# A change to a kernel

A Trainium2 kernel in raw Bass. Each change is traced through the code before it is run; then its result is given, and at the end why.

## The inputs

The reference program's inputs, by name, type and shape:

~~~text
x: float32 [4, 256, 128]
ctx_1024: float32 [4, 256, 128]
fside_1xSxS2_0: float32 [1, 256, 256]
fside_SxS2_0: float32 [256, 256]
mask_Bx1xSxS2_ik1: int32 [4, 1, 256, 256]
mask_BxS2_bk0: bool [4, 256]
g_xattn: float32 [4]
g_ffn: float32 [4]
L0_xattn_adj: float32 [256, 256]
L0_xattn_Wq: float32 [128, 128]
L0_xattn_bq: float32 [128]
L0_xattn_Wk: float32 [128, 128]
L0_xattn_bk: float32 [128]
L0_xattn_Wv: float32 [128, 128]
L0_xattn_bv: float32 [128]
L0_xattn_Wo: float32 [128, 128]
L0_xattn_bo: float32 [128]
L0_ffn_weight: float32 [128, 128]
L0_ffn_bias: float32 [128]
L1_xattn_in_proj_w: float32 [384, 128]
L1_xattn_in_proj_b: float32 [384]
L1_xattn_out_proj_w: float32 [128, 128]
L1_xattn_out_proj_b: float32 [128]
L1_ffn_w_r1: float32 [128, 32]
L1_ffn_b_r1: float32 [32]
L1_ffn_w_r2: float32 [32, 8]
L1_ffn_b_r2: float32 [8]
L1_ffn_w_h1: float32 [128, 32]
L1_ffn_b_h1: float32 [32]
L1_ffn_w_h2: float32 [32, 1]
L1_ffn_b_h2: float32 [1]
L1_ffn_expert_w1: float32 [8, 256, 64]
L1_ffn_expert_b1: float32 [8, 64]
L1_ffn_expert_w2: float32 [8, 64, 384]
L1_ffn_expert_b2: float32 [8, 384]
L1_ffn_w_s1: float32 [256, 64]
L1_ffn_b_s1: float32 [64]
L1_ffn_w_s2: float32 [64, 384]
L1_ffn_b_s2: float32 [384]
L1_ffn_shared_weight: float32 []
L1_ffn_w_f1: float32 [128, 256]
L1_ffn_b_f1: float32 [256]
L1_ffn_w_f2: float32 [256, 128]
L1_ffn_b_f2: float32 [128]
L1_ffn_integration_weight: float32 [128]
L1_ffn_mu: float32 [128]
L2_xattn_Wq: float32 [128, 128]
L2_xattn_bq: float32 [128]
L2_xattn_Wk: float32 [128, 128]
L2_xattn_bk: float32 [128]
L2_xattn_Wv: float32 [128, 128]
L2_xattn_bv: float32 [128]
L2_xattn_Wo: float32 [128, 128]
L2_xattn_bo: float32 [128]
L2_ffn_w_gate: int32 [384, 128]
L2_ffn_w_up: int32 [384, 128]
L2_ffn_w_down: int32 [128, 384]
L3_xattn_Wq: float32 [128, 512]
L3_xattn_Wkv: float32 [128, 1024]
L3_xattn_Wout: float32 [512, 128]
L3_xattn_gm: float32 [128]
L3_xattn_bm: float32 [128]
L3_xattn_gl: float32 [128]
L3_xattn_bl: float32 [128]
L3_ffn_w_gate: float32 [128, 8]
L3_ffn_c_fc: float32 [8, 128, 384]
L3_ffn_c_proj: float32 [8, 192, 128]
~~~

## The kernel

This version passes the check below. Parts that the changes do not touch are left out, as marked.

~~~python
from contextlib import ExitStack
import concourse.bass as bass
from concourse import mybir
P = 128
B, S, D = 4, 256, 128
TOK = B * S
NT = TOK // P
TPB = S // P
NC = TOK // 512
H16, DH = 16, 8
PAD = 32
HG = P // PAD
# ... lines 13 to 23 left out
EPS = 1e-5
# ... lines 25 to 28 left out
UNITS = 64
# ... lines 30 to 77 left out
COL, NCOL = columns()
EDGES = [0, COL["wk1"][0], COL["wr1"][0], COL["wq3"][0], COL["wg"][0], NCOL]
CI, _at = {}, 0
for _n, _w in [("bk0", 1), ("bk1", 1), ("bk2", 1), ("bq0", 1), ("bq1", 1), ("bq2", 1),
               ("bv0", 4), ("bv1", 4), ("bv2", 4), ("br1", 1),
               ("bh1", 1), ("bh2", 1), ("be1", 5), ("bf1", 2), ("bf2", 1), ("iw", 1), ("mu", 1),
# ... lines 84 to 89 stand in the diff
        def sb(name, shape, dt=F32):
            return stack.enter_context(nc.sbuf_tensor(name, shape, dt))
        def sem(name):
            return stack.enter_context(nc.semaphore(name))
        bank = [stack.enter_context(nc.psum_tensor(f"bank{i}", [P, 512], F32)) for i in range(8)]
        W = sb("W", [P, NCOL])
        X = sb("X", [P, NT, D])
        XN = sb("XN", [P, NT, D])
        XT = sb("XT", [P, TOK])
        CT = sb("CT", [P, TOK])
        ADJ = sb("ADJ", [P, 3, TPB, S])
        PADW = sb("PADW", [P, B * S // 4], I32)
# ... lines 102 to 104 left out
        ARENA = sb("ARENA", [P, 20480])
        RING = sb("RING", [P, 13, 512])
        small = sb("small", [P, 848])
        NMX = sb("NMX", [P, 2 * UNITS])
        SUMS = sb("SUMS", [P, 2 * UNITS])
        def w(name, a=0, b=None, rows=P, row0=0):
            at, width = COL[name]
            return W[row0:row0 + rows, at + a:at + (width if b is None else b)]
        def col(name, i=0, rows=P):
            at = COL["cols"][0] + CI[name][0] + i
            return W[0:rows, at:at + 1]
        ident = w("ident")
# ... lines 117 to 120 left out
        BQS = small[:, 8:11]
        NANQ, NANB = small[:, 20:28], small[:, 28:32]
        STAT = small[:, 32:80].rearrange("p (t s) -> p t s", t=NT)
        MV = small[:, 80:96].rearrange("p (t s) -> p t s", t=NT)
        RSTD = small[:, 96:104]
        VE = small[:, 104:112]
        HALF = small[:, 112:120]
# ... lines 128 to 144 left out
        TOTS = small[:, 636:700].rearrange("p (t e) -> p t e", t=NT)
        IWH = small[:, 536:537]
        BH2H = small[:, 535:536]
        QS = ARENA[:, 0:8192].bitcast(BF16).rearrange("p (h t) -> p h t", h=H16)
        KS = ARENA[:, 8192:12288].bitcast(BF16).rearrange("p (j t) -> p j t", j=H16 // 2)
# ... lines 150 to 155 stand in the diff
        KT3 = ARENA[:, 4096:12288].rearrange("p (g b k) -> p g b k", g=4, b=B)
        V3 = ARENA[:, 12288:20480].rearrange("p (b t f) -> p b t f", b=B, t=4)
        OTR = XT[:, 0:2 * S].rearrange("p (s q) -> p s q", s=2)
        OTN = XN[:, :, :].rearrange("p t d -> p (t d)").rearrange("p (g q) -> p g q", g=4)
        CX = RING[:, 8:10, :].rearrange("p a (t d) -> p (a t) d", d=D)
        XQ = ARENA[:, 17664:18176].bitcast(BF16)
        W8Q = ARENA[:, 18176:18240].bitcast(BF16)
        HIDR = ARENA[:, 0:5120].rearrange("p (e t) -> p e t", e=5)
        WE2P = ARENA[:, 5120:5120 + (NE + 1) * 3 * D].rearrange("p (e f) -> p e f", e=NE + 1)
        NERR = ARENA[:, 8576:9600]
        VEL = ARENA[:, 9600:10624]
        GACC = ARENA[:, 10624:11648]
        BACC = ARENA[:, 11648:12672]
# ... lines 169 to 172 left out
        WBF = small[:, 540:572].bitcast(BF16).rearrange("p (t e) -> p t e", t=NT)
# ... lines 174 to 194 left out
        s_ld = [sem(f"s_ld{i}") for i in range(len(EDGES) - 1)]
        s_ldx = sem("s_ldx")
        s_ldc = sem("s_ldc")
        s_ldcx = sem("s_ldcx")
        s_ldm = sem("s_ldm")
        s_ldw = sem("s_ldw")
# ... lines 201 to 207 stand in the diff
        s_rstd = sem("s_rstd")
# ... lines 209 to 220 stand in the diff
        s_rs = sem("s_rs")
        s_s = sem("s_s")
        s_max = sem("s_max")
        s_exp = sem("s_exp")
        s_t = sem("s_t")
        s_te, s_to = sem("s_te"), sem("s_to")
# ... lines 227 to 243 left out
        s_int = sem("s_int")
        s_win = sem("s_win")
        s_fw = sem("s_fw")
        scratch = [nc.dram_tensor(f"scratch{i}", (H16 * 6 * DH, TOK), BF16, kind="Internal").ap() for i in range(6)]
        block = stack.enter_context(nc.Block())
        class Ring:
            def __init__(self, banks, full, empty, full0=0, empty0=0):
                self.banks, self.full, self.empty, self.n = banks, full, empty, 0
                self.full0, self.empty0 = full0, empty0
            def fill(self, eng):
                k = len(self.banks)
                if self.n >= k:
                    eng.wait_ge(self.empty, self.empty0 + self.n - k + 1)
                self.n += 1
                return bank[self.banks[(self.n - 1) % k]]
            def take(self, eng):
                self.n += 1
                eng.wait_ge(self.full, self.full0 + self.n)
# ... lines 262 to 268 stand in the diff
                    k = self.n - 2
                    eng.wait_ge(self.empty, k // NE * (NE + 1) + k % NE + 1)
                self.n += 1
                return bank[self.banks[(self.n - 1) % 2]]
        def weight_ring():
            return WeightRing((4, 5), s_fw, s_t1)
        def half(c):
            return slice(c * 512, (c + 1) * 512)
        @block.sync
        def _(sp):
            sp.dma_start(X[:, :, :], x_in).then_inc(s_ldx, 16)
            sp.dma_start(W[:, 0:EDGES[1]], w_in[:, 0:EDGES[1]]).then_inc(s_ld[0], 16)
            sp.dma_start(CT[:, :], ctxT_in).then_inc(s_ldc, 16)
# ... lines 282 to 314 stand in the diff
                sp.dma_start(out[:, t, :], X[:, t, :]).then_inc(s_out, 16)
            sp.wait_ge(s_out, 16 * NT)
        @block.gpsimd
        def _(pool):
            n_link, n_ln = [0], [0]
            def link(ins):
# ... lines 321 to 330 stand in the diff
                for b in range(B):
                    for q in range(TPB):
                        if a == 0:
                            i = b * TPB + q
                            link(nc.gpsimd.tensor_scalar(ADJM[:, b, q, :], ADJM[:, b, q, :], NANQ[:, i:i + 1], None,
                                                         ALU.add))
                        elif a == 2:
                            link(nc.gpsimd.tensor_scalar(ADJM[:, b, q, :], PADM[:, b, :], -BIG, NANB[:, b:b + 1],
                                                         ALU.mult, ALU.add))
                        else:
                            link(nc.gpsimd.tensor_scalar(ADJM[:, b, q, :], PADM[:, b, :], -BIG, None, ALU.mult))
                        nc.gpsimd.tensor_tensor(ADJM[:, b, q, :], ADJM[:, b, q, :], ADJ[:, a, q, :],
                                                ALU.add).then_inc(s_adjm, 1)
            def clear():
                link(nc.gpsimd.memset(ARENA[:, 0:8192], 0.0))
# ... lines 346 to 369 stand in the diff
                nc.gpsimd.memset(XNF, 0.0).then_inc(s_pad, 1)
                pool.wait_ge(s_ld[2], 16)
                link(nc.gpsimd.memset(WE2P, 0.0))
                pairs = w("we2").rearrange("p (j f) -> p j f", f=3 * D)
# ... lines 374 to 376 left out
                for u in range(FU):
# ... lines 378 to 380 left out
                    for acc, term, s_term, s_sum in ((sum1, SP_OF(u), s_t1, s_a1), (GACC, term2, s_t2, s_a2)):
                        pool.wait_ge(s_term, u + 1)
                        if e == 0:
                            nc.gpsimd.tensor_copy(acc[:, half(c)], term).then_inc(s_sum, 1)
                        else:
                            pool.wait_ge(s_sum, u)
# ... lines 387 to 428 stand in the diff
                                             bias=col("bm"), scale=col("gm")).then_inc(s_ea, 1)
                    for m in range(8):
                        g, c = m // 2, m % 2
                        nc.scalar.activation(KT3[:, g, 2 * c:2 * c + 2, 0:S],
                                             ra.take(act)[:, :].rearrange("p (b k) -> p b k", b=2),
                                             ACT.Copy).then_inc(s_ea, 1)
                    for t in range(NT):
                        nc.scalar.activation(V3[:, t // 2, t % 2, :], ra.take(act)[:, :],
                                             ACT.Copy).then_inc(s_ea, 1)
                    for c in range(NC):
                        nc.scalar.activation(XT[:, half(c)], ra.take(act)[:, :], ACT.Identity,
                                             bias=col("bl"), scale=col("gl")).then_inc(s_ea, 1)
                    for m in range(8):
                        g, c = m // 2, m % 2
                        nc.scalar.activation(KT3[:, g, 2 * c:2 * c + 2, S:2 * S],
                                             ra.take(act)[:, :].rearrange("p (b k) -> p b k", b=2),
                                             ACT.Copy).then_inc(s_ea, 1)
                    for t in range(NT):
                        nc.scalar.activation(V3[:, t // 2, 2 + t % 2, :], ra.take(act)[:, :],
                                             ACT.Copy).then_inc(s_ea, 1)
                    for m in range(8):
                        g, c = m // 2, m % 2
                        nc.scalar.activation(QT3[:, g, half(c)], ra.take(act)[:, :], ACT.Copy,
                                             scale=float(DH8) ** 0.5).then_inc(s_ea, 1)
                for t in range(UNITS + 9):
                    if t < UNITS:
# ... lines 455 to 461 left out
                        else:
                            for q in range(2):
                                nc.scalar.activation(P_OF(n)[:, q * S:(q + 1) * S], S_OF(n)[:, q, :], ACT.Exp,
                                                     bias=NMX[:, 2 * t + q:2 * t + q + 1], scale=-1.0,
# ... lines 466 to 468 left out
                    if 0 <= u < UNITS and u % 2 == 0:
                        n = base + u
                        act.wait_ge(s_t, n + 1)
                        if u >= 6:
                            act.wait_ge(s_fa, PV_AT[a] + (u - 6) // 4 + 1)
                        nc.scalar.activation(PT_OF(n), bank[2 + n % 2][:, :], ACT.Copy).then_inc(s_te, 1)
                    if t >= 8 and (t - 8) % 4 == 0 and (t - 8) // 4 < UNITS // 4:
                        g = (t - 8) // 4
                        G = base // 4 + g
                        src = ra.take(act)
                        if g >= 2:
                            act.wait_ge(s_eb, OUT_AT[a][g - 2])
                        nc.scalar.activation(OTR[:, G % 2, :], src[:, 0:S], ACT.Copy).then_inc(s_ea, 1)
            act.wait_ge(s_ld[0], 16)
# ... lines 483 to 490 left out
            act.wait_ge(s_ld[1], 16)
# ... lines 492 to 494 left out
            act.wait_ge(s_ld[2], 16)
# ... lines 496 to 506 left out
            def hidden(c, pairs):
                for j in pairs:
                    rows = P if j < 4 else HID1
                    nc.scalar.activation(HIDR[0:rows, j, half(c)], r3.take(act)[0:rows, :], ACT.Gelu,
                                         bias=col("be1", j, rows=rows)).then_inc(s_ea, 1)
            def refine(c):
                for j, (name, i, rows) in enumerate((("bh1", 0, 32), ("bf1", 0, P), ("bf1", 1, P))):
                    nc.scalar.activation(HIDR[0:rows, j, half(c)], r3.take(act)[0:rows, :], ACT.Gelu,
                                         bias=col(name, i, rows=rows)).then_inc(s_ea, 1)
            def halting(c):
                nc.scalar.activation(HIDR[:, 3, half(c)], r3.take(act)[:, :], ACT.Tanh, bias=BH2H,
                                     scale=0.5).then_inc(s_ea, 1)
                nc.scalar.activation(HIDR[:, 4, half(c)], r3.take(act)[:, :], ACT.Identity,
                                     bias=col("bf2")).then_inc(s_ea, 1)
# ... lines 521 to 526 left out
            for i in range(FU // 3):
                p, g = divmod(i, 3)
                for u in range(3 * i, 3 * i + 3):
                    act.wait_ge(s_ex, u + 1)
                    nc.scalar.activation(SP_OF(u), SP_OF(u), ACT.Ln, bias=1.0).then_inc(s_lin, 1)
# ... lines 532 to 537 left out
                for u in range(3 * i, 3 * i + 3):
                    e = u % (NE + 1)
                    src = r3.take(act)
                    if u >= 8:
                        act.wait_ge(s_a2, u - 7)
                    nc.scalar.activation(GT_OF(u), src[:, :], ACT.Tanh, bias=BE2H[:, 3 * e + 2:3 * e + 3],
                                         scale=0.5).then_inc(s_ea, 1)
                    if p >= NC:
                        nc.scalar.activation(AT_OF(u), r3.take(act)[:, :], ACT.Tanh, bias=BE2H[:, 3 * e:3 * e + 1],
                                             scale=0.5).then_inc(s_ea, 1)
# ... lines 548 to 556 left out
            act.wait_ge(s_ld[3], 16)
# ... lines 558 to 561 left out
            for h in range(3):
                for c in range(NC):
                    nc.scalar.activation(SG[:, h, half(c)], ra.take(act)[:, :], ACT.Silu).then_inc(s_ea, 1)
# ... lines 565 to 569 left out
            empty_xt()
            act.wait_ge(s_log, 2)
            for t in range(NT):
                nc.scalar.activation(EXPL[:, t, :], LOG[:, t, :], ACT.Exp, bias=NML[:, t:t + 1]).then_inc(s_el, 1)
            for e in range(NE):
                for c in range(NC):
                    for j in range(2):
                        k = (e * NC + c) * 2 + j
                        src = ra.take(act)
                        if k >= 2:
                            act.wait_ge(s_ed, HU_AT + k - 1)
# ... lines 581 to 587 stand in the diff
                for i, (lhsT, rhs) in enumerate(terms):
                    m = lhsT.shape[-1]
# ... lines 590 to 611 stand in the diff
                            t = 4 * c + i
                            mm = nc.tensor.matmul(bk[:, i * D:(i + 1) * D], CT[:, t * P:(t + 1) * P], w(f"wv{a}"),
                                                  start=True, stop=True)
# ... lines 615 to 627 stand in the diff
                        src = CT if part == 0 else XT
                        turn(CX if part == 0 else XN)
                        pe.wait_ge(s_ea, ra.n)
                        for m in range(8):
                            g, c = m // 2, m % 2
                            product(ra, [(w("wk3", g * P, (g + 1) * P), src[:, half(c)])], s_fa)
                        for t in range(NT):
                            product(ra, [(src[:, t * P:(t + 1) * P], w("wv3"))], s_fa)
                    for m in range(8):
                        g, c = m // 2, m % 2
                        product(ra, [(w("wq3", g * P, (g + 1) * P), XT[:, half(c)])], s_fa)
                pe.wait_ge(s_ea, ra.n)
                if rd.n:
                    pe.wait_ge(s_ed, rd.n)
                otr_at = {}
                for t in range(UNITS + 11):
                    if t < UNITS:
# ... lines 645 to 647 left out
                            pe.wait_ge(s_exp if three else s_max, 2 * n - 2)
                        bk = bank[n % 2]
                        if three:
                            h2, qt = j % 2, j // 2
                            mm = nc.tensor.matmul(bk[:, :],
# ... lines 653 to 660 stand in the diff
                                                      QS[:, h, b * S + q * P:b * S + (q + 1) * P],
                                                      KS[:, h // 2, b * S:(b + 1) * S], start=True, stop=True)
                        mm.then_inc(s_s, 1)
                    u = t - 3
                    if 0 <= u < UNITS:
# ... lines 666 to 669 left out
                        bk = bank[2 + n % 2]
                        for kt in range(4 if three else 2):
                            for q in range(1 if three else 2):
                                o = kt * P if three else kt * S + q * P
                                i = kt * P if three else q * S + kt * P
                                mm = nc.tensor.transpose(bk[:, o:o + P], P_OF(n)[:, i:i + P], ident)
                        mm.then_inc(s_t, 1)
                    if t >= 7 and (t - 7) % 4 == 0 and (t - 7) // 4 < UNITS // 4:
# ... lines 678 to 682 left out
                        bk = ra.fill(pe)
                        if three:
                            for qt in range(2):
                                for kt in range(4):
                                    for h2 in range(2):
                                        pt = PT_OF(base + 4 * G + 2 * qt + h2)
                                        mm = nc.tensor.matmul(bk[64 * h2:64 * h2 + 64, qt * P:(qt + 1) * P],
# ... lines 690 to 692 left out
                        else:
                            for kt in range(2):
                                for j in range(4):
                                    f = DH * (4 * g + j)
                                    mm = nc.tensor.matmul(bk[PAD * j:PAD * j + PAD, 0:S],
# ... lines 698 to 700 left out
                        mm.then_inc(s_fa, 1)
                        otr_at[G] = ra.n
                    if t >= 10 and (t - 10) % 4 == 0 and (t - 10) // 4 < UNITS // 4:
                        G = (t - 10) // 4
                        bk = rb.fill(pe)
# ... lines 706 to 708 left out
                        for j in range(8 if not three else 4):
# ... lines 710 to 712 left out
                            mm = nc.tensor.matmul(bk[m * h2:m * h2 + m, qt * P:(qt + 1) * P],
                                                  SUMS[:, i:i + 1].to_broadcast([P, m]),
                                                  ident, start=True, stop=True)
                        mm.then_inc(s_fb, 1)
                    if t >= 24 and (t - 24) % 16 == 0:
                        b = (t - 24) // 16
                        pe.wait_ge(s_eb, rb.n)
# ... lines 720 to 725 left out
            pe.wait_ge(s_ld[0], 16)
# ... lines 727 to 835 left out
            for t in range(NT):
                if t == 4:
                    pe.wait_ge(s_int, 4)
                bk = rb.fill(pe)
                nc.tensor.transpose(bk[:, 0:P], INT1[:, t * P:(t + 1) * P], ident).then_inc(s_fb, 1)
            if LAST < 5:
                return
            pe.wait_ge(s_ld[3], 16)
# ... lines 844 to 853 left out
            pe.wait_ge(s_ed, rd.n)
# ... lines 855 to 861 left out
            pe.wait_ge(s_ld[4], 16)
            turn(XN)
            pe.wait_ge(s_ea, ra.n)
            bk = rb.fill(pe)
            for t in range(NT):
                mm = nc.tensor.matmul(bk[:, t * NE:(t + 1) * NE], XT[:, t * P:(t + 1) * P], w("wg"),
                                      start=True, stop=True)
            mm.then_inc(s_fb, 1)
# ... lines 870 to 872 left out
            for e in range(NE + 1):
                if e < NE:
                    for c in range(NC):
                        for j in range(2):
                            f = e * FF3 + j * AF
                            product(ra, [(w("wfc", f, f + AF), XT[:, half(c)])], s_fa)
                            f += 2 * AF
                            product(rd, [(w("wfc", f, f + AF), XT[:, half(c)])], s_fd)
                if e >= 1:
                    p = e - 1
                    pe.wait_ge(s_ed, rd.n - (2 * NC if e < NE else 0))
                    for t in range(NT):
                        product(rb, [(HE[0:AF, p % 2, j, t * P:(t + 1) * P],
                                      w("wpj", (2 * p + j) * D, (2 * p + j + 1) * D, rows=AF)) for j in range(2)],
# ... lines 887 to 893 stand in the diff
                ins.then_inc(s_dve, 1)
            def settle():
                dve.wait_ge(s_dve, n_link[0])
# ... lines 897 to 920 stand in the diff
                                               ALU.mult, ALU.add).then_inc(s_eb, 1)
            def written():
                dve.wait_ge(s_eb, rb.n)
            def finish():
                for t in range(NT):
                    nc.vector.tensor_copy(VE, HALF).then_inc(s_x, 1)
                    dve.wait_ge(s_x, t + 1)
            def attention(a):
                three = a == 3
                base = UNITS * a
                if three:
                    dve.wait_ge(s_ldcx, 16)
                    layernorm(CX, CX)
# ... lines 934 to 949 stand in the diff
                        b = t // 16
                        if not three:
                            dve.wait_ge(s_adjm, (a * B + b + 1) * TPB)
                            if n >= 3:
                                dve.wait_ge(s_exp, 2 * n - 4)
                        dve.wait_ge(s_s, n + 1)
                        if three:
                            nc.vector.tensor_reduce(NMX[:, 2 * t:2 * t + 1], bank[n % 2][:, :], AX.X, ALU.max,
                                                    negate=True).then_inc(s_max, 2)
                        else:
                            for q in range(2):
                                nc.vector.tensor_tensor_reduce(
                                    out=S_OF(n)[:, q, :], in0=bank[n % 2][:, q * S:(q + 1) * S],
# ... lines 963 to 965 left out
                    if 0 <= u < UNITS and u % 2 == 1:
                        n = base + u
                        dve.wait_ge(s_t, n + 1)
                        if u >= 6:
                            dve.wait_ge(s_fa, PV_AT[a] + (u - 6) // 4 + 1)
                        nc.vector.tensor_copy(PT_OF(n), bank[2 + n % 2][:, :]).then_inc(s_to, 1)
# ... lines 972 to 976 left out
                    if t >= 10 and (t - 10) % 4 == 0 and (t - 10) // 4 < UNITS // 4:
                        G = (t - 10) // 4
                        GG = base // 4 + G
                        src = rb.take(dve)
# ... lines 981 to 987 left out
            def top2(k):
                src = rb.take(dve)
                nc.vector.tensor_copy(LOG.rearrange("p t e -> p (t e)"), src[:, 0:NT * NE]).then_inc(s_eb, 1)
                dve.wait_ge(s_eb, rb.n)
                nc.vector.tensor_reduce(NML, LOG, AX.X, ALU.max, negate=True).then_inc(s_log, 1)
# ... lines 993 to 1005 left out
            dve.wait_ge(s_ld[0], 16)
# ... lines 1007 to 1016 left out
            nc.vector.tensor_copy(VE, HALF).then_inc(s_set, 1)
# ... lines 1018 to 1024 left out
            dve.wait_ge(s_xn, n_xn[0])
            nc.vector.tensor_reduce(AMAX[:, 0:1], XNF, AX.X, ALU.max, apply_absolute_value=True).then_inc(s_am, 1)
            nc.vector.tensor_reduce(AMAX[:, 1:2], w("w8"), AX.X, ALU.max,
                                    apply_absolute_value=True).then_inc(s_am, 1)
            for t in range(NT):
                chain(nc.vector.scalar_tensor_tensor(X[:, t, :], w("b8"), GATE[:, 1:2], X[:, t, :],
                                                     ALU.mult, ALU.add))
# ... lines 1032 to 1034 left out
            link(nc.vector.tensor_scalar(SCL, SCL, 448.0, None, ALU.mult))
            def grid(dst, src, n, scale, t1, t2):
                link(nc.vector.tensor_scalar(t1, src, scale, None, ALU.mult))
                link(nc.vector.tensor_scalar(t2.bitcast(U32), t1.bitcast(U32), 0x7F800000, None, ALU.bitwise_and))
                link(nc.vector.tensor_scalar(t2, t2, 2.0 ** -6, 1.5 * 2.0 ** 20, ALU.max, ALU.mult))
                link(nc.vector.tensor_tensor(t1, t1, t2, ALU.add))
                nc.vector.tensor_tensor(dst, t1, t2, ALU.subtract).then_inc(s_q8, 1)
            T1, T2 = ARENA[:, 15616:16640], ARENA[:, 16640:17664]
            grid(W8Q[:, :], w("w8"), D, SCL[:, 1:2], T1[:, 0:D], T2[:, 0:D])
            dve.wait_ge(s_q8, 1)
            dve.wait_ge(s_ea, XT_AT[0])
            grid(XQ[:, :], XT[:, :], TOK, SCL[:, 0:1], T1, T2)
            link(nc.vector.tensor_tensor(UNS, SCL[:, 0:1], SCL[:, 1:2], ALU.mult))
            link(nc.vector.reciprocal(UNS, UNS))
            link(nc.vector.tensor_tensor(UNS, UNS, GATE[:, 1:2], ALU.mult))
            for t in range(NT):
                nc.vector.scalar_tensor_tensor(X[:, t, :], rb.take(dve)[:, 0:D], UNS, X[:, t, :],
                                               ALU.mult, ALU.add).then_inc(s_eb, 1)
            written()
# ... lines 1054 to 1060 left out
            dve.wait_ge(s_ld[2], 16)
# ... lines 1062 to 1077 left out
            for i in range(3):
                link(nc.vector.tensor_copy(WBF, WT8))
                part = nc.vector.tensor_copy(XN[:, :, NE * i:NE * (i + 1)], WBF)
# ... lines 1081 to 1083 left out
            part.then_inc(s_wt, 1)
            def minus_error(p, cur):
                c = p % NC
                nc.vector.tensor_scalar(NERR[:, half(c)], cur[:, half(c)], -1.0, col("mu"), ALU.mult,
                                        ALU.add).then_inc(s_nerr, 1)
            def clamped(i):
                for u in range(3 * i, 3 * i + 3):
# ... lines 1091 to 1093 left out
                    nc.vector.tensor_scalar(SP_OF(u), bank[u % 3][:, :], be2[:, u % (NE + 1), 1:2], CLAMP,
                                            ALU.add, ALU.min).then_inc(s_mn, 1)
            def softplus(i):
                for u in range(3 * i, 3 * i + 3):
                    dve.wait_ge(s_lin, u + 1)
                    nc.vector.scalar_tensor_tensor(SP_OF(u), bank[u % 3][:, :], be2[:, u % (NE + 1), 1:2], SP_OF(u),
                                                   ALU.add, ALU.max).then_inc(s_bm, 1)
            def terms(u):
                p, e = divmod(u, NE + 1)
                sp, gt, at = SP_OF(u), GT_OF(u), AT_OF(u)
                wgt = rw.take(dve)[:, :] if e < NE else None
                dve.wait_ge(s_bm, u + 1)
                if p < NC:
                    if e < NE:
                        nc.vector.tensor_tensor(sp, sp, wgt, ALU.mult).then_inc(s_t1, 1)
                    else:
                        nc.vector.tensor_scalar(sp, sp, SWC, None, ALU.mult).then_inc(s_t1, 1)
                    dve.wait_ge(s_t1, u + 1)
                    dve.wait_ge(s_ea, SIG_AT[u])
                    nc.vector.scalar_tensor_tensor(gt, gt, 1.0, sp, ALU.add, ALU.mult).then_inc(s_t2, 1)
# ... lines 1114 to 1181 left out
            for h in range(3):
                for c in range(NC):
                    k = h * NC + c
                    src = rd.take(dve)
                    dve.wait_ge(s_ea, SILU_AT[0] + k + 1)
                    nc.vector.tensor_tensor(HU[:, h, half(c)], src[:, :], SG[:, h, half(c)],
                                            ALU.mult).then_inc(s_ed, 1)
# ... lines 1189 to 1207 left out
            src = rb.take(dve)
            nc.vector.tensor_copy(POS.rearrange("p t e -> p (t e)"), src[:, 0:NT * NE]).then_inc(s_eb, 1)
            src = rb.take(dve)
            nc.vector.tensor_copy(TOTS.rearrange("p t e -> p (t e)"), src[:, 0:NT * NE]).then_inc(s_eb, 1)
            dve.wait_ge(s_eb, rb.n)
# ... lines 1213 to 1219 left out
            for e in range(NE + 1):
                if e < NE:
                    for c in range(NC):
                        for j in range(2):
                            k = (e * NC + c) * 2 + j
                            src = rd.take(dve)
                            dve.wait_ge(s_ea, SILU_AT[1] + k + 1)
                            if e >= 2:
                                dve.wait_ge(s_fb, rb.n)
                            nc.vector.tensor_tensor(HE[0:AF, e % 2, j, half(c)], src[0:AF, :], RING[0:AF, k % 2, :],
                                                    ALU.mult).then_inc(s_ed, 1)
                if e >= 1:
                    p = e - 1
                    dve.wait_ge(s_eb, rb.n)
                    for t in range(NT):
                        src = rb.take(dve)[:, 0:D]
                        if p == 0:
                            nc.vector.tensor_scalar(ACC[:, t, :], src, WT8[:, t, p:p + 1], None,
                                                    ALU.mult).then_inc(s_eb, 1)
                        else:
                            nc.vector.scalar_tensor_tensor(ACC[:, t, :], src, WT8[:, t, p:p + 1], ACC[:, t, :],
                                                           ALU.mult, ALU.add).then_inc(s_eb, 1)
            dve.wait_ge(s_eb, rb.n)
            for t in range(NT):
# ... lines 1244 to 1250 stand in the diff
    pv.append(xt0 + proj)
    att1 = xt0 + att
    xt1 = att1 + 2
    n = xt1 + 2 + 2
# ... lines 1255 to 1314 left out
    for a, (wq, bq, wk, bk, wv, bv, wo, bo) in enumerate(att):
# ... lines 1316 to 1395 left out
~~~

## The check

Each version is built for the chip and then run in the instruction-level simulator with its race detector on. The run must end, and the outputs must be finite and agree with the reference within bounds. A version can fail by a data race, a semaphore race, a deadlock, NaN or inf, wrong values, a read of memory that it has not written, or a refusal by the build. The simulator fills memory that was never written with NaN and refuses most reads of bytes that still belong to an earlier tile. The race detector takes semaphore waits and drains, with what follows from them, as order. Queue order serves between TensorE's matmuls and transposes, except in the row-tile case below; on another engine it does not order a compute instruction's write after an earlier compute instruction's read, whatever the distance. It also counts as data races, when nothing orders them, two engines on one PSUM bank and 32-partition quadrant, reads included; two matmuls from different row tiles of one tiling mode into one bank and quadrant; and two Pool instructions in which different Q7 cores both read or both write the same 16 partitions, the cores being counted from each operand's start partition. A wait on an engine's compute instruction covers its earlier compute instructions. Most reads of SBUF or PSUM bytes last written under another tensor's name are refused, padding included.

## Change 1, to the kernel above

~~~diff
--- before.py
+++ after.py
@@ -84,6 +84,8 @@
                ("sw", 1), ("gm", 1), ("bm", 1), ("gl", 1), ("bl", 1)]:
     CI[_n] = (_at, _w)
     _at += _w
+PIECES = [(0, S), (S, 2 * S), (2 * S, 4 * S)]
+QK_AT = [2, 9, 12]
 LAST = 8
 def program(nc, x_in, ctx_in, ctxT_in, w_in, adj_in, mask_in, pad_in, wint_in, out):
     with ExitStack() as stack:
@@ -150,6 +152,7 @@
         V = ARENA[:, 14336:14336 + NT * VW].rearrange("p (t f) -> p t f", t=NT)
         KF, QF = ARENA[:, 15616:16640], ARENA[:, 16640:17664]
         KP = ARENA[:, 17664:19200].bitcast(BF16).rearrange("p (w t) -> p w t", w=3)
+        KFS = [KF, ARENA[:, 19200:20224], ARENA[:, 12288:13312]]
         QP = RING[:, 0:3, :].rearrange("p a b -> p (a b)").bitcast(BF16).rearrange("p (w t) -> p w t", w=3)
         BOR = small[0:1, 720:848]
         QT3 = ARENA[:, 0:4096].rearrange("p (g t) -> p g t", g=4)
@@ -201,7 +204,6 @@
         s_out = sem("s_out")
         s_dve = sem("s_dve")
         s_pool = sem("s_pool")
-        s_act = sem("s_act")
         s_set = sem("s_set")
         s_gate = sem("s_gate")
         s_var = sem("s_var")
@@ -209,12 +211,12 @@
         s_xn = sem("s_xn")
         s_fa, s_ea = sem("s_fa"), sem("s_ea")
         s_fb, s_eb = sem("s_fb"), sem("s_eb")
-        s_fc, s_ec = sem("s_fc"), sem("s_ec")
         s_fd, s_ed = sem("s_fd"), sem("s_ed")
         s_adjm = sem("s_adjm")
-        s_kf, s_kp = sem("s_kf"), sem("s_kp")
-        s_qf, s_qp = sem("s_qf"), sem("s_qp")
-        s_fk = sem("s_fk")
+        s_fk, s_ek = sem("s_fk"), sem("s_ek")
+        s_kp = sem("s_kp")
+        s_kr = sem("s_kr")
+        s_qp = sem("s_qp")
         s_kw, s_qw = sem("s_kw"), sem("s_qw")
         s_ks, s_qs = sem("s_ks"), sem("s_qs")
         s_zero = sem("s_zero")
@@ -262,7 +264,7 @@
                 return bank[self.banks[(self.n - 1) % len(self.banks)]]
         def rings():
             return (Ring((6, 7), s_fa, s_ea), Ring((4, 5), s_fb, s_eb),
-                    Ring((2, 3), s_fc, s_ec), Ring((0, 1), s_fd, s_ed))
+                    Ring((2, 3), s_fk, s_ek), Ring((0, 1), s_fd, s_ed))
         class WeightRing(Ring):
             def fill(self, eng):
                 if self.n >= 2:
@@ -282,33 +284,49 @@
             sp.dma_start(ADJ[:, :, :, :], adj_in).then_inc(s_ldm, 16)
             sp.dma_start(MASK, mask_in).then_inc(s_ldm, 16)
             sp.dma_start(PADW[:, :], pad_in).then_inc(s_ldm, 16)
-            def stack(a):
-                def out_and_in(side, parts, slots, cut, stack_of, s_w, n_w, s_r):
-                    rows = scratch[2 * a + side].rearrange("(h i d) t -> i h d t", h=H16, i=6)
-                    for i, part in enumerate(slots):
-                        sp.dma_start(rows[i][:, :, cut], parts[:, part, cut]).then_inc(s_w, 16)
-                    sp.wait_ge(s_w, 16 * 6 * n_w)
-                    back = scratch[2 * a + side].rearrange("(j e r) t -> e r j t", e=2, r=6 * DH)
-                    for e in range(2):
-                        sp.dma_start(stack_of(e)[:, :, cut], back[e][:, :, cut]).then_inc(s_r, 16)
-                sp.wait_ge(s_zero, 1 if a < 2 else 2)
-                sp.wait_ge(s_kp, a + 1)
-                out_and_in(0, KP, (0, 0, 0, 1, 1, 2), slice(0, TOK), lambda e: KS[64 * e:64 * e + 48, :, :],
-                           s_kw, a + 1, s_ks)
-                for c in range(NC):
-                    sp.wait_ge(s_qp, NC * a + c + 1)
-                    out_and_in(1, QP, (0, 1, 2, 0, 1, 0), half(c), lambda e: QS[64 * e:64 * e + 48, e::2, :],
-                               s_qw, NC * a + c + 1, s_qs)
-            stack(0)
-            for i in range(1, 5):
+            sp.dma_start(W[:, EDGES[1]:EDGES[2]], w_in[:, EDGES[1]:EDGES[2]]).then_inc(s_ld[1], 16)
+            def write(side, parts, slots, cut, ready, n_ready, written):
+                rows = scratch[side].rearrange("(h i d) t -> i h d t", h=H16, i=6)
+                for part in range(3):
+                    sp.wait_ge(ready, n_ready + part + 1)
+                    for i in slots[part]:
+                        sp.dma_start(rows[i][:, :, cut], parts[:, part, cut]).then_inc(written, 16)
+            def read(side, dst, cut, written, n_written, done):
+                sp.wait_ge(written, n_written)
+                rows = scratch[side].rearrange("(j e r) t -> e r j t", e=2, r=6 * DH)
+                for e in range(2):
+                    sp.dma_start(dst(e)[:, :, cut], rows[e][:, :, cut]).then_inc(done, 16)
+            def write_keys(a):
+                write(a, KP, ((0, 1, 2), (3, 4), (5,)), slice(0, TOK), s_kp, 3 * a, s_kw)
+            def read_keys(a):
+                read(a, lambda e: KS[64 * e:64 * e + 48, :, :], slice(0, TOK), s_kw, 96 * (a + 1), s_ks)
+            def queries(a):
+                for k in range(len(PIECES) + 1):
+                    if k < len(PIECES):
+                        write(3 + a, QP, ((0, 3, 5), (1, 4), (2,)), slice(*PIECES[k]), s_qp,
+                              3 * (len(PIECES) * a + k), s_qw)
+                    if k >= 1:
+                        read(3 + a, lambda e: QS[64 * e:64 * e + 48, e::2, :], slice(*PIECES[k - 1]), s_qw,
+                             96 * (len(PIECES) * a + k), s_qs)
+            write_keys(0)
+            sp.wait_ge(s_zero, 1)
+            read_keys(0)
+            queries(0)
+            for i in range(2, 5):
                 sp.dma_start(W[:, EDGES[i]:EDGES[i + 1]], w_in[:, EDGES[i]:EDGES[i + 1]]).then_inc(s_ld[i], 16)
             sp.dma_start(WINT[:, :, :], wint_in).then_inc(s_ldw, 16)
+            write_keys(1)
+            write_keys(2)
             if LAST >= 3:
-                stack(1)
+                sp.wait_ge(s_s, UNITS)
+                read_keys(1)
+                queries(1)
             if LAST >= 5:
-                stack(2)
+                sp.wait_ge(s_zero, 2)
+                read_keys(2)
+                queries(2)
             if LAST >= 7:
-                sp.wait_ge(s_var, 6)
+                sp.wait_ge(s_var, 9)
                 sp.dma_start(CX, ctx_in).then_inc(s_ldcx, 16)
             for t in range(NT):
                 sp.wait_ge(s_x, t + 1)
@@ -321,10 +339,13 @@
                 n_link[0] += 1
                 ins.then_inc(s_pool, 1)
                 pool.wait_ge(s_pool, n_link[0])
-            def root():
+            def root(a=0, b=NT):
                 n_ln[0] += 1
                 pool.wait_ge(s_var, n_ln[0])
-                nc.gpsimd.tensor_tensor(RSTD, VE, HALF, ALU.pow).then_inc(s_rstd, 1)
+                nc.gpsimd.tensor_tensor(RSTD[:, a:b], VE[:, a:b], HALF[:, a:b], ALU.pow).then_inc(s_rstd, 1)
+            def roots():
+                root(0, TPB)
+                root(TPB, NT)
             def masks(a):
                 if a > 0:
                     pool.wait_ge(s_max, 2 * UNITS * a)
@@ -346,24 +367,33 @@
                 link(nc.gpsimd.memset(ARENA[:, 8192:12288], 0.0))
                 nc.gpsimd.memset(ARENA[:, 14336:14336 + NT * VW], 0.0).then_inc(s_zero, 1)
             def key_parts(a):
-                pool.wait_ge(s_kf, NC * (a + 1))
-                link(nc.gpsimd.tensor_copy(KP[:, 0, :], KF))
+                KF = KFS[a]
+                pool.wait_ge(s_ek, (2, 7, 9)[a])
+                if a:
+                    pool.wait_ge(s_kw, 96 * a)
+                nc.gpsimd.tensor_copy(KP[:, 0, :], KF).then_inc(s_kp, 1)
+                pool.wait_ge(s_kp, 3 * a + 1)
                 link(nc.gpsimd.tensor_tensor(KF, KF, KP[:, 0, :], ALU.subtract))
-                link(nc.gpsimd.tensor_copy(KP[:, 1, :], KF))
+                nc.gpsimd.tensor_copy(KP[:, 1, :], KF).then_inc(s_kp, 1)
+                pool.wait_ge(s_kp, 3 * a + 2)
                 nc.gpsimd.tensor_tensor(KP[:, 2, :], KF, KP[:, 1, :], ALU.subtract).then_inc(s_kp, 1)
             clear()
+            pool.wait_ge(s_kp, 1)
+            nc.gpsimd.tensor_tensor(KF, KF, KP[:, 0, :], ALU.subtract).then_inc(s_kr, 1)
+            pool.wait_ge(s_kp, 2)
+            nc.gpsimd.tensor_tensor(KP[:, 2, :], KF, KP[:, 1, :], ALU.subtract).then_inc(s_kp, 1)
             pool.wait_ge(s_set, 1)
-            root()
-            key_parts(0)
+            roots()
             masks(0)
+            key_parts(1)
+            key_parts(2)
             if LAST >= 2:
                 root()
                 pool.wait_ge(s_am, 2)
                 nc.gpsimd.partition_all_reduce(AMAXR, AMAX, P, bass.bass_isa.ReduceOp.max).then_inc(s_amr, 1)
             if LAST >= 3:
                 masks(1)
-                root()
-                key_parts(1)
+                roots()
             if LAST >= 4:
                 root()
                 pool.wait_ge(s_ea, XT_AT[2])
@@ -387,42 +417,45 @@
                             nc.gpsimd.tensor_tensor(acc[:, half(c)], acc[:, half(c)], term,
                                                     ALU.add).then_inc(s_sum, 1)
             if LAST >= 5:
-                root()
+                pool.wait_ge(s_int, 2 * NC)
                 clear()
-                key_parts(2)
+                roots()
                 masks(2)
             for _ in range({6: 1, 7: 4, 8: 5}.get(LAST, 0)):
                 root()
         @block.scalar
         def _(act):
-            ra, rb, rc, rd = rings()
-            n_link = [0]
-            def link(ins):
-                n_link[0] += 1
-                ins.then_inc(s_act, 1)
-                act.wait_ge(s_act, n_link[0])
-            def empty_xt():
+            ra, rb, rk, rd = rings()
+            def empty_xt(cuts=[(0, 512), (512, 1024)]):
+                for a, b in cuts:
+                    nc.scalar.activation(XT[:, a:b], ra.take(act)[:, 0:b - a], ACT.Copy).then_inc(s_ea, 1)
+            def keys(a):
                 for c in range(NC):
-                    nc.scalar.activation(XT[:, half(c)], ra.take(act)[:, :], ACT.Copy).then_inc(s_ea, 1)
+                    nc.scalar.activation(KFS[a][:, half(c)], rk.take(act)[:, :], ACT.Identity,
+                                         bias=col(f"bk{a}")).then_inc(s_ek, 1)
             def attention(a):
                 three = a == 3
                 base = UNITS * a
                 if not three:
-                    for c in range(NC):
-                        act.wait_ge(s_fk, 2 * NC * a + c + 1)
-                        nc.scalar.activation(KF[:, half(c)], bank[2 + c][:, :], ACT.Identity,
-                                             bias=col(f"bk{a}")).then_inc(s_kf, 1)
+                    if a == 0:
+                        keys(0)
+                        act.wait_ge(s_ek, NC)
+                        nc.scalar.activation(KP[:, 0, :], KF, ACT.Copy).then_inc(s_kp, 1)
+                        act.wait_ge(s_kr, 1)
+                        nc.scalar.activation(KP[:, 1, :], KF, ACT.Copy).then_inc(s_kp, 1)
                     act.wait_ge(s_zero, 1 if a < 2 else 2)
                     for c in range(NC):
                         nc.scalar.activation(V[:, 4 * c:4 * c + 4, 0:D],
                                              ra.take(act)[:, :].rearrange("p (t f) -> p t f", t=4),
                                              ACT.Copy).then_inc(s_ea, 1)
                     nc.scalar.activation(BOR, ra.take(act)[0:1, 0:D], ACT.Copy).then_inc(s_ea, 1)
-                    empty_xt()
-                    for c in range(NC):
-                        act.wait_ge(s_fk, 2 * NC * a + NC + c + 1)
-                        nc.scalar.activation(QF[:, half(c)], bank[2 + c][:, :], ACT.Identity,
-                                             bias=BQS[:, a:a + 1], scale=float(DH) ** -0.5).then_inc(s_qf, 1)
+                    for t0, t1 in PIECES:
+                        empty_xt([(t0, t1)])
+                        nc.scalar.activation(QF[:, t0:t1], rk.take(act)[:, 0:t1 - t0], ACT.Identity,
+                                             bias=BQS[:, a:a + 1], scale=float(DH) ** -0.5).then_inc(s_ek, 1)
+                    if a == 0:
+                        keys(1)
+                        keys(2)
                 else:
                     for c in range(NC):
                         nc.scalar.activation(CT[:, half(c)], ra.take(act)[:, :], ACT.Identity,
@@ -581,7 +614,7 @@
                         nc.scalar.activation(RING[0:AF, k % 2, :], src[0:AF, :], ACT.Silu).then_inc(s_ea, 1)
         @block.tensor
         def _(pe):
-            ra, rb, rc, rd = rings()
+            ra, rb, rk, rd = rings()
             n_xn = [0]
             def product(ring, terms, sem_full, cols=None):
                 bk = ring.fill(pe)
@@ -590,22 +623,26 @@
                     mm = nc.tensor.matmul(bk[0:m, 0:rhs.shape[-1]], lhsT, rhs, start=(i == 0),
                                           stop=(i == len(terms) - 1))
                 mm.then_inc(sem_full, 1)
-            def turn(src):
+            def turn(src, t0=0, t1=NT):
+                for t in range(t0, t1):
+                    if (t - t0) % 4 == 0:
+                        bk = ra.fill(pe)
+                    pe.wait_ge(s_xn, NT * n_xn[0] + t + 1)
+                    i = (t - t0) % 4
+                    mm = nc.tensor.transpose(bk[:, i * P:(i + 1) * P], src[:, t, :], ident)
+                    if i == 3 or t == t1 - 1:
+                        mm.then_inc(s_fa, 1)
+                if t1 == NT:
+                    n_xn[0] += 1
+            def keys(a):
                 for c in range(NC):
-                    bk = ra.fill(pe)
-                    for i in range(4):
-                        t = 4 * c + i
-                        pe.wait_ge(s_xn, NT * n_xn[0] + t + 1)
-                        mm = nc.tensor.transpose(bk[:, i * P:(i + 1) * P], src[:, t, :], ident)
-                    mm.then_inc(s_fa, 1)
-                n_xn[0] += 1
+                    product(rk, [(w(f"wk{a}"), CT[:, half(c)])], s_fk)
             def attention(a):
                 three = a == 3
                 base = UNITS * a
                 if not three:
-                    for c in range(NC):
-                        nc.tensor.matmul(bank[2 + c][:, :], w(f"wk{a}"), CT[:, half(c)], start=True,
-                                         stop=True).then_inc(s_fk, 1)
+                    if a == 0:
+                        keys(0)
                     for c in range(NC):
                         bk = ra.fill(pe)
                         for i in range(4):
@@ -615,13 +652,15 @@
                         mm.then_inc(s_fa, 1)
                     product(ra, [(col(f"bv{a}", g), w(f"wo{a}", g * P, (g + 1) * P)) for g in range(NG)]
                             + [(w("ones", 0, 1, rows=1), w(f"bo{a}", rows=1))], s_fa)
-                    turn(XN)
-                    pe.wait_ge(s_ea, ra.n)
-                    pe.wait_ge(s_kf, NC * (a + 1))
-                    for c in range(NC):
-                        nc.tensor.matmul(bank[2 + c][:, :], w(f"wq{a}"), XT[:, half(c)], start=True,
-                                         stop=True).then_inc(s_fk, 1)
-                    pe.wait_ge(s_qf, NC * (a + 1))
+                    for t0, t1 in PIECES:
+                        turn(XN, t0 // P, t1 // P)
+                        pe.wait_ge(s_ea, ra.n)
+                        product(rk, [(w(f"wq{a}"), XT[:, t0:t1])], s_fk)
+                    if a == 0:
+                        pe.wait_ge(s_ld[1], 16)
+                        keys(1)
+                        keys(2)
+                    pe.wait_ge(s_ek, rk.n)
                     pe.wait_ge(s_ks, 32 * (a + 1))
                 else:
                     for part in range(2):
@@ -653,8 +692,8 @@
                                                   QT3[64 * h2:64 * h2 + 64, g, b * S + qt * P:b * S + (qt + 1) * P],
                                                   KT3[64 * h2:64 * h2 + 64, g, b, :], start=True, stop=True)
                         else:
-                            if t % 32 == 0:
-                                pe.wait_ge(s_qs, 32 * (NC * a + t // 32 + 1))
+                            if t % 16 == 0:
+                                pe.wait_ge(s_qs, 32 * (len(PIECES) * a + min(b, 2) + 1))
                             h = 4 * g + j
                             for q in range(2):
                                 mm = nc.tensor.matmul(bk[:, q * S:(q + 1) * S],
@@ -887,7 +926,7 @@
                                 s_fb)
         @block.vector
         def _(dve):
-            ra, rb, rc, rd = rings()
+            ra, rb, rk, rd = rings()
             n_link, n_ln, n_xn = [0], [0], [0]
             def chain(ins):
                 n_link[0] += 1
@@ -897,24 +936,26 @@
             def link(ins):
                 chain(ins)
                 settle()
-            def layernorm(src, dst, last=True):
-                for t in range(NT):
-                    chain(nc.vector.bn_stats(STAT[:, t, :], src[:, t, :]))
-                settle()
-                for t in range(NT):
-                    chain(nc.vector.bn_aggr(MV[:, t, :], STAT[:, t, :]))
-                settle()
-                nc.vector.tensor_scalar(VE, MV[:, :, 1], EPS, None, ALU.add).then_inc(s_var, 1)
-                n_ln[0] += 1
-                dve.wait_ge(s_rstd, n_ln[0])
-                for t in range(NT):
-                    ins = nc.vector.tensor_scalar(dst[:, t, :], src[:, t, :], MV[:, t, 0:1], RSTD[:, t:t + 1],
-                                                  ALU.subtract, ALU.mult)
-                    if last:
-                        ins.then_inc(s_xn, 1)
-                        n_xn[0] += 1
-                    else:
-                        chain(ins)
+            def layernorm(src, dst, last=True, cuts=((0, NT),)):
+                for a, b in cuts:
+                    for t in range(a, b):
+                        chain(nc.vector.bn_stats(STAT[:, t, :], src[:, t, :]))
+                    settle()
+                    for t in range(a, b):
+                        chain(nc.vector.bn_aggr(MV[:, t, :], STAT[:, t, :]))
+                    settle()
+                    nc.vector.tensor_scalar(VE[:, a:b], MV[:, a:b, 1], EPS, None, ALU.add).then_inc(s_var, 1)
+                for a, b in cuts:
+                    n_ln[0] += 1
+                    dve.wait_ge(s_rstd, n_ln[0])
+                    for t in range(a, b):
+                        ins = nc.vector.tensor_scalar(dst[:, t, :], src[:, t, :], MV[:, t, 0:1], RSTD[:, t:t + 1],
+                                                      ALU.subtract, ALU.mult)
+                        if last:
+                            ins.then_inc(s_xn, 1)
+                            n_xn[0] += 1
+                        else:
+                            chain(ins)
                 settle()
             def residual(block_no, t, src):
                 nc.vector.scalar_tensor_tensor(X[:, t, :], src, GATE[:, block_no:block_no + 1], X[:, t, :],
@@ -934,16 +975,19 @@
                     layernorm(X, XN, last=False)
                     layernorm(XN, XN)
                 else:
-                    layernorm(X, XN)
-                    for c in range(NC):
-                        dve.wait_ge(s_qf, NC * a + c + 1)
-                        q = QF[:, half(c)]
-                        link(nc.vector.tensor_copy(QP[:, 0, half(c)], q))
-                        link(nc.vector.tensor_tensor(q, q, QP[:, 0, half(c)], ALU.subtract))
-                        link(nc.vector.tensor_copy(QP[:, 1, half(c)], q))
-                        nc.vector.tensor_tensor(QP[:, 2, half(c)], q, QP[:, 1, half(c)],
+                    layernorm(X, XN, cuts=((0, TPB), (TPB, NT)))
+                    for k, (t0, t1) in enumerate(PIECES):
+                        dve.wait_ge(s_ek, QK_AT[a] + k + 1)
+                        q = QF[:, t0:t1]
+                        n = 3 * (len(PIECES) * a + k)
+                        nc.vector.tensor_copy(QP[:, 0, t0:t1], q).then_inc(s_qp, 1)
+                        dve.wait_ge(s_qp, n + 1)
+                        link(nc.vector.tensor_tensor(q, q, QP[:, 0, t0:t1], ALU.subtract))
+                        nc.vector.tensor_copy(QP[:, 1, t0:t1], q).then_inc(s_qp, 1)
+                        dve.wait_ge(s_qp, n + 2)
+                        nc.vector.tensor_tensor(QP[:, 2, t0:t1], q, QP[:, 1, t0:t1],
                                                 ALU.subtract).then_inc(s_qp, 1)
-                    dve.wait_ge(s_qw, 16 * 6 * NC * (a + 1))
+                    dve.wait_ge(s_qw, 96 * len(PIECES) * (a + 1))
                 for t in range(UNITS + 11):
                     if t < UNITS:
                         n = base + t
@@ -1244,7 +1288,7 @@
                 nc.vector.scalar_tensor_tensor(X[:, t, :], ACC[:, t, :], GATE[:, 7:8], X[:, t, :],
                                                ALU.mult, ALU.add).then_inc(s_x, 1)
 def counts():
-    group, proj = UNITS // 4, 5
+    group, proj = UNITS // 4, 2 + 1 + len(PIECES)
     att = proj + group
     pv = [proj]
     xt0 = att + 2
~~~

### Trace

1. The hunks, in the diff's order.
- Constants: `PIECES` (columns 0:256, 256:512, 512:1024) and `QK_AT = [2, 9, 12]`.
- Buffers: `KFS` adds ARENA 19200:20224 and 12288:13312 as key staging.
- Semaphores: `s_act`, `s_fc/s_ec`, `s_kf`, `s_qf` go, and `s_ek`, `s_kr` come. Ring (2, 3) now runs on `s_fk/s_ek`.
- SP: `write`, `read`, `write_keys`, `read_keys`, `queries`. The keys of all three attentions are written to scratch early. The CX wait becomes `s_var` 9.
- Pool: `root(a, b)`, `roots`, `key_parts` with early `s_kp`; `key_parts(1)` and `(2)` run right after `masks(0)`. `clear()` moves before the roots and waits `s_int`.
- ACT: `keys(a)`, a split of K parts for a=0, queries per piece.
- PE: `turn` by range, `keys`, queries per piece, `s_qs` wait every 16 units.
- DVE: layernorm cuts, queries per piece, `s_qw` waits. `proj` in `counts` becomes 2+1+3.

2. Do the counts on `s_ek` agree? In attention 0 ACT takes keys(0) as 1, 2, pieces as 3, 4, 5, keys(1) as 6, 7 and keys(2) as 8, 9. Attention 1 gives 10 to 12, attention 2 gives 13 to 15. `QK_AT` 2, 9, 12 gives waits 3..5, 10..12, 13..15, and `(2, 7, 9)[a]` matches the keys. PE fills in the same order, so the banks agree: fill 10 is bank 3 on both sides.

3. Are ring A's counts right? V takes 2 fills, BOR 1, and `turn(XN,0,2)`, `(2,4)`, `(4,8)` one each: 6, which is `2 + 1 + len(PIECES)`. `n_xn` rises only when `t1 == NT`. The `s_xn` wait for t=7 is 8, as before.

4. Do the `s_var` counts hold? Attention 0 gives 2, the FP8 block 3, attention 1 gives 5, the refine block 6, attention 2 gives 8, the next norm 9. The old 6 plus three extra cuts is 9. The Pool roots match one to one: `roots()`, `root()`, `roots()`, `root()`, `roots()`.

5. The a=0 key parts. ACT writes KP part 0 (`s_kp` 1). Pool waits 1, subtracts in place (`s_kr` 1). ACT waits `s_kr`, writes part 1 (`s_kp` 2). Pool waits 2 and writes part 2 (3). The two engines' increments on `s_kp` are ordered by waits. ACT's own read of KF is behind `act.wait_ge(s_ek, NC)`. No fault there.

6. Can SP stop for good? `write_keys(0)` needs ACT and Pool only; `queries(0)` needs DVE pieces; `W` segments follow; `write_keys(1)` needs `key_parts(1)`, which waits `s_kw` 96 and `s_ek` 7. PE reaches `keys(1)` after `s_ld[1]`, which SP issues before any of this. `write_keys(2)` waits `s_kp` 7, behind Pool's wait for `s_kw` 192. Then `s_s` 64 from attention 0. No cycle appears.

7. Can other increments meet `read_keys(1)`'s wait of `s_kw` 192 after `write_keys(2)` is issued? Those DMAs are issued only after `s_kp` 7, itself behind `s_kw` 192, so the threshold was reached by the first twelve alone.

8. The same question for `s_qw`. With k=1, SP writes piece 1 and then waits 96 for piece 0. Twelve DMAs may be in flight and nothing holds the second six until the first six have landed. "DMA: Bandwidth & Descriptors" in the Trainium skill says that completions of one issuing engine are not FIFO and that in-flight DMAs sharing one semaphore can meet a wait too early. This is a hazard on the chip. The older code, which passes, has a similar shape in `s_qs`: the reads of c=1 may be in flight while PE waits 32. So the detector may treat one queue's increments as ordered; the exposure is real but its report is uncertain.

9. Who else uses KP's bytes, ARENA 17664:19200? Part 0 is 17664:18176, part 1 is 18176:18688, part 2 is 18688:19200. `XQ = ARENA[:, 17664:18176]` is exactly part 0, and `W8Q = ARENA[:, 18176:18240]` lies in part 1. DVE writes W8Q and XQ in the FP8 block, after attention 0 and before attention 1.

Formerly only the a=0 keys had been through KP by then. SP waited `s_kw` 96 before reading back, and PE waited `s_ks` 32 before its scores, which DVE's work follows.

Now the a=2 keys pass through KP too. Pool writes parts with `s_kp` 7, 8, 9, and SP's six DMAs read KP and raise `s_kw` from 192 to 288.

10. What orders those six DMA reads before `grid(W8Q[:, :], ...)` and `grid(XQ[:, :], ...)`? DVE waits `s_rstd` for norm 3, which covers Pool's `key_parts(2)` instructions and the `s_kw` 192 they waited for (a=1's reads). It does not cover DMAs issued after `s_kp` 7 to 9.

DVE's `s_qw` wait of 288 concerns queries issued before `write_keys(1)`. The only wait for `s_kw` 288 is in `read_keys(2)`, on SP, after `s_zero` 2. The next SP work that others observe, `s_ks` 64 from `read_keys(1)`, is awaited by PE in attention 1, after the FP8 block. The `s_ld` and `s_ldw` loads are issued before these writes.

Lines 1007 to 1034 are partly left out, but they are unchanged. In the old version `s_kw` could reach only 96 at this point, so no unseen unchanged wait can demand 288. DVE's writes to W8Q and XQ are therefore unordered with the DMA reads of KP: a write after a read with no semaphore between.

11. `KFS` regions: 19200:20224 is free of KP and V as printed. 12288:13312 lies between KS and V, but other views are left out. `keys(2)` reads `wk2` after only `s_ld[1]`; `columns()` is left out, so whether `wk2` lies before `wr1` is undecided.

12. The moved `clear()` waits `s_int` 4 rather than the norm. The readers of ARENA 8192:12288 at that time are partly left out, so no verdict rests on it.

13. Weighing: the KP reuse holds for every schedule as far as order goes, though in time the DMAs likely finish long before, so values would stay right. The `s_qw` wait is earlier in the program but resembles a form that passed. The `wk2` load could also show as a race or unwritten read. The forecast is a data race in SBUF between SP's DMAs of the third keys out of KP and VectorE's FP8 operands W8Q and XQ.

Verdict before the run: it fails with a data race (chance of passing: 17 in 100).

### Result

The version failed with a semaphore race.

~~~text
SemaphoreRace: SP (I-91) waits for semaphore $131 s_qw >= 96, which can be met by SP (I-73) (incremented it to 16), SP (I-74) (incremented it to 32), SP (I-75) (incremented it to 48), SP (I-77) (incremented it to 64), SP (I-78) (incremented it to 80), SP (I-80) (incremented it to 96) and also by SP (I-82) (incremented it to 112), SP (I-83) (incremented it to 128), SP (I-84) (incremented it to 144), SP (I-86) (incremented it to 160), SP (I-87) (incremented it to 176), SP (I-89) (incremented it to 192): on hardware the wait may pass after either.
~~~

## Trying a fix

Step 8 found it: I-91 is the wait for 96, I-73 to I-80 piece 0's writes, I-82 to I-89 piece 1's. The pipelined `queries` gives `s_qs` the same slip. Both need one semaphore per piece; step 10's KP reuse needs `s_kw` 288.

~~~diff
--- before.py
+++ after.py
@@ -218,6 +218,7 @@
         s_kr = sem("s_kr")
         s_qp = sem("s_qp")
-        s_kw, s_qw = sem("s_kw"), sem("s_qw")
-        s_ks, s_qs = sem("s_ks"), sem("s_qs")
+        s_kw, s_ks = sem("s_kw"), sem("s_ks")
+        s_qw = [sem(f"s_qw{i}") for i in range(len(PIECES))]
+        s_qs = [sem(f"s_qs{i}") for i in range(len(PIECES))]
         s_zero = sem("s_zero")
         s_rs = sem("s_rs")
@@ -305,8 +306,8 @@
                     if k < len(PIECES):
                         write(3 + a, QP, ((0, 3, 5), (1, 4), (2,)), slice(*PIECES[k]), s_qp,
-                              3 * (len(PIECES) * a + k), s_qw)
+                              3 * (len(PIECES) * a + k), s_qw[k])
                     if k >= 1:
-                        read(3 + a, lambda e: QS[64 * e:64 * e + 48, e::2, :], slice(*PIECES[k - 1]), s_qw,
-                             96 * (len(PIECES) * a + k), s_qs)
+                        read(3 + a, lambda e: QS[64 * e:64 * e + 48, e::2, :], slice(*PIECES[k - 1]), s_qw[k - 1],
+                             96 * (a + 1), s_qs[k - 1])
             write_keys(0)
             sp.wait_ge(s_zero, 1)
@@ -694,5 +695,5 @@
                         else:
                             if t % 16 == 0:
-                                pe.wait_ge(s_qs, 32 * (len(PIECES) * a + min(b, 2) + 1))
+                                pe.wait_ge(s_qs[min(b, 2)], 32 * (a + 1))
                             h = 4 * g + j
                             for q in range(2):
@@ -988,5 +989,6 @@
                         nc.vector.tensor_tensor(QP[:, 2, t0:t1], q, QP[:, 1, t0:t1],
                                                 ALU.subtract).then_inc(s_qp, 1)
-                    dve.wait_ge(s_qw, 96 * len(PIECES) * (a + 1))
+                    for k in range(len(PIECES)):
+                        dve.wait_ge(s_qw[k], 96 * (a + 1))
                 for t in range(UNITS + 11):
                     if t < UNITS:
@@ -1085,4 +1087,5 @@
                 nc.vector.tensor_tensor(dst, t1, t2, ALU.subtract).then_inc(s_q8, 1)
             T1, T2 = ARENA[:, 15616:16640], ARENA[:, 16640:17664]
+            dve.wait_ge(s_kw, 288)
             grid(W8Q[:, :], w("w8"), D, SCL[:, 1:2], T1[:, 0:D], T2[:, 0:D])
             dve.wait_ge(s_q8, 1)
~~~

Each piece's semaphore now counts only its own six writes or two reads per attention. The next attention's increments follow SP's wait on `s_qw[k]` and, for `s_qs[k]`, the wait for `s_s` 64 or `s_zero` 2. VectorE's wait for 288 cannot close a cycle, since the third keys need nothing from the FP8 block. Four more semaphores are taken. The left-out views over ARENA 12288:13312 and the place of `wk2` remain the main risk. Chance of passing: 72 in 100.

The patched version passed the check.

The run confirms that the patched version as a whole passes; it was not run on a chip. The patch cures the `s_qw` fault and leaves piece 1's writes free to overlap piece 0's, so the pipelining stays. A semaphore per piece is what keeps that overlap; it is not the only cure, since waiting for one batch before the next is issued, as the old code did for its writes, would also make the count unambiguous. The `s_qs` split and VectorE's wait for `s_kw` 288 rest on the code, since no run tested either alone. That wait gives up only the overlap of the third keys' writes with the FP8 operands.

## Why change 1 failed

By the skill page on DMA, two DMAs in flight that share one semaphore can fill each other's count. Before the change, `sp.wait_ge(s_w, 16 * 6 * n_w)` stood straight after each batch in `out_and_in`, ahead of the next batch.

A chip would be exposed too: that page reports stale data from this pattern on trn2, and here `read` could fetch scratch rows that have not landed. Not run.

The trace in hindsight. Step 8 found the exact wait and the rule, then discounted both: "the detector may treat one queue's increments as ordered". That rested on the old `s_qs`, taken to be of the same shape. In the old code SP waited for `s_qw` 192 between the two read batches. That count took in writes issued after the first reads, and a DMA's increment lands only after the earlier writes of its DMA engine, so it likely ordered the first reads before the second. The old `s_qw` wait, directly after its own batch, was the right comparison.

Step 6 says that `write_keys(0)` needs ACT and Pool only, but it also needs TensorE, whose `keys(0)` fills the banks that ACT takes; the patched version keeps that order and ends, so no deadlock came of it.

Step 13 carried the comparison of step 8 on and ranked the KP reuse of steps 9 and 10 first. The code supports that second fault: the third keys' DMAs read bytes that `W8Q` and `XQ` overwrite. How the detector would have reported it alone is not run. The `wk2` and `clear()` doubts in steps 11 and 12 cannot be settled from the printed lines, but the patched version keeps both places unchanged and passes, so the check finds no fault in them.

To carry over. When a change software-pipelines DMA batches on one counting semaphore, check at each wait whether the next batch has already been issued. If it has, and nothing orders its increments after those that the wait counts, an intermediate threshold does not identify the earlier batch, even when one engine issues both.
